# A change to a kernel

A Trainium2 kernel in Tile for eight cores. Each change is traced through the code before it is run; then its result is given, and at the end why.

## The inputs

From the reference program:

~~~python
kernel_name = 'mk_adj_resnorm_d2_adj_128_1c81bb'
~~~

The reference program's inputs, by name, type and shape, before any split over the cores:

~~~text
x: bfloat16 [2708, 128]
adj: bfloat16 [2708, 2708]
L0_gnn_msg_w: bfloat16 [128, 256]
L0_gnn_msg_b: bfloat16 [128]
L0_gnn_upd_w: bfloat16 [128, 256]
L0_gnn_upd_b: bfloat16 [128]
L0_gnn_ln_w: bfloat16 [128]
L0_gnn_ln_b: bfloat16 [128]
L1_gnn_Wq: bfloat16 [128, 128]
L1_gnn_bq: bfloat16 [128]
L1_gnn_Wk: bfloat16 [128, 128]
L1_gnn_bk: bfloat16 [128]
L1_gnn_Wv: bfloat16 [128, 128]
L1_gnn_bv: bfloat16 [128]
L1_gnn_Ws: bfloat16 [128, 128]
L1_gnn_bs: bfloat16 [128]
L1_gnn_Wb: bfloat16 [384, 1]
~~~

## The kernel

This version passes the check below. Parts that the changes do not touch are left out, as marked.

~~~python
import contextlib
import numpy as np
import ml_dtypes
import concourse.bass as bass
import concourse.tile as tile
from concourse import mybir
BF = mybir.dt.bfloat16
F32 = mybir.dt.float32
U16 = mybir.dt.uint16
I16 = mybir.dt.int16
I32 = mybir.dt.int32
U8 = mybir.dt.uint8
A = mybir.AluOpType
AX = mybir.AxisListType
ACT = mybir.ActivationFunctionType
N = 2708
D = 128
NC = 8
R = 339
P = 113
T = 3
LAST = N - R
# ... lines 23 to 25 left out
NSEG = 16
K = 24
NE = 8
E = NE * 128
ECAP = 1020
LMAX = 60.0
H, C = 4, 32
def input_shard_spec():
    return {}
def kernel(tc, ins, outs):
# ... lines 36 to 49 left out
    cparts = dict(
        ident=np.eye(128, dtype=f),
# ... lines 52 to 57 left out
        headsel=(pp[:, None] // C == np.arange(H)[None, :]).astype(f),
# ... lines 59 to 67 left out
    with contextlib.ExitStack() as es:
        cpool = es.enter_context(tc.sbuf_pool(name="cpool", bufs=1))
        wk = es.enter_context(tc.sbuf_pool(name="wk", bufs=2))
# ... lines 71 to 73 left out
        def small():
            return ps_s.tile([128, 512], F32, name="ps_small")
        def big():
            return ps_b.tile([128, 512], F32, name="ps_big")
        def acc():
            return ps_a.tile([128, 512], F32, name="ps_acc")
# ... lines 80 to 83 left out
        ones = cpool.tile([1, 128], BF, name="ones")
# ... lines 85 to 97 left out
        adjt = [a[0:P] for a in adjb]
# ... lines 99 to 115 left out
        nc.sync.dma_start(out=adjt[1][:, 0:8 * SEG], in_=adj_v[:, 1, 0:8 * SEG])
        nc.sync.dma_start(out=own[:], in_=own_d[bass.ds(pid, 1), :, :].rearrange("o p t -> (o p) t"))
        nc.sync.dma_start(out=xall[:, 2:7], in_=x[2 * R:7 * R, :].rearrange("(s p t) c -> p s t c", s=5, t=T))
        nc.sync.dma_start(out=adjt[1][:, 8 * SEG:N], in_=adj_v[:, 1, 8 * SEG:N])
        nc.sync.dma_start(out=xall[:, 7], in_=x[LAST:N, :].rearrange("(p t) c -> p t c", t=T))
        nc.sync.dma_start(out=xo[:], in_=x[bass.ds(base, R), :].rearrange("(p t) c -> p t c", t=T))
        nc.sync.dma_start(out=adjt[2][:], in_=adj_v[:, 2, :])
# ... lines 123 to 125 left out
        for i, n in enumerate(["L0_gnn_msg_b", "L0_gnn_upd_b", "L1_gnn_bq", "L1_gnn_bs", "L1_gnn_bk", "L1_gnn_bv"]):
            nc.sync.dma_start(out=brow[:, i], in_=ins[n][:].unsqueeze(0))
        nc.sync.dma_start(out=bcol[:, 0:1], in_=ins["L1_gnn_bk"][:].unsqueeze(1))
        nc.sync.dma_start(out=bcol[:, 1:2], in_=ins["L1_gnn_bv"][:].rearrange("(h c) -> c h", h=H).unsqueeze(2))
        nc.sync.dma_start(out=bcol[:, 2:3], in_=ins["L1_gnn_bq"][:].unsqueeze(1))
# ... lines 131 to 138 left out
        trii1 = cv["trii"][:, P - 1:P]
        ident, headsel = cv["ident"], cv["headsel"]
        steps = []
        def at(when, fn, *args):
            steps.append((when, len(steps), fn, args))
        def emit():
            for _, _, fn, args in sorted(steps, key=lambda e: e[:2]):
                fn(*args)
            steps.clear()
        V, S, G, PE = nc.vector, nc.scalar, nc.gpsimd, nc.tensor
        def lnorm_stats(src, name):
            st = wk.tile([P, nc.vector.BN_STATS_DIM], F32, name=name + "_st")
            mv = wk.tile([P, nc.vector.BN_AGGR_DIM], F32, name=name + "_mv")
            rs = wk.tile([P, 1], F32, name=name + "_rs")
            nc.vector.bn_stats(out=st[:], in_=src)
            nc.vector.bn_aggr(out=mv[:], in_=st[:])
# ... lines 155 to 166 stand in the diff
        MTa = [cpool.tile([128, NE, P], BF, name=f"MTa{t}") for t in range(T)]
        idxl = [cpool.tile([128, NE * 8], U16, name=f"idxl{t}") for t in range(T)]
        aii = [cpool.tile([P, 1], F32, name=f"aii{t}") for t in range(T)]
        dia = [cpool.tile([P, P], BF, name=f"dia{t}") for t in range(T)]
        W = 3 * K + 3
        tab = [cpool.tile([P, W], BF, name=f"tab{t}") for t in range(T)]
        rid = cpool.tile([P, 1], F32, name="rid")
        nc.gpsimd.iota(rid[:], pattern=[[0, 1]], base=1, channel_multiplier=1, allow_small_or_imprecise_dtypes=True)
        for t in range(T):
            nc.gpsimd.tensor_copy(out=tab[t][:, 3 * K + 2:3 * K + 3], in_=rid[:])
        cand = [cpool.tile([P, NSEG * 8], F32, name=f"cand{t}") for t in range(T)]
        deg = cpool.tile([P, T], F32, name="deg")
        ncap = cpool.tile([P, T], F32, name="ncap")
        sel = [cpool.tile([128, NE, 3], BF, name=f"sel{t}") for t in range(T)]
        selb = [cpool.tile([128, NE, W], BF, name=f"selb{t}") for t in range(T)]
        top = [cpool.tile([P, K], F32, name=f"top{t}") for t in range(T)]
        def halves(a, ty):
            return a[:].bitcast(ty).rearrange("p (k two) -> p k two", two=2)
        def key_copy(t, c0, c1, eng=S):
            (S.copy if eng is S else eng.tensor_copy)(out=halves(key[t], BF)[:, c0:c1, 1], in_=adjt[t][:, c0:c1])
        def seg_max(t, s):
            V.max(out=cand[t][:, 8 * s:8 * s + 8], in_=key[t][:, s * SEG:min(N, (s + 1) * SEG)])
        cnd = [cpool.tile([P, NSEG * 8], F32, name=f"cnd{t}") for t in range(T)]
        off = [cpool.tile([P, 2], F32, name=f"off{t}") for t in range(T)]
        dist = [cpool.tile([P, E], BF, name=f"dist{t}") for t in range(2)]
        po_t, kb_t, ohk_t, prod_t, rhs_t, pi_t, pq_t = {}, {}, {}, {}, {}, {}, {}
        def edge_chain(t, w):
            val = halves(top[t], BF)[:, :, 1]
            def c_cnd():
                V.scalar_tensor_tensor(out=cnd[t][:], in0=halves(cand[t], U16)[:, :, 0], scalar=own[:, t:t + 1], in1=cand[t][:], op0=A.not_equal, op1=A.mult)
# ... lines 197 to 200 left out
            def c_deg():
                vj = wk.tile([P, K], F32, name="vj")
                V.tensor_scalar(out=vj[:], in0=val, scalar1=0.0, scalar2=0.0, op0=A.is_gt, op1=A.add, accum_out=deg[:, t:t + 1])
            def c_pre():
                degb = wk.tile([P, 1], BF, name="degb")
                V.tensor_copy(out=degb[:], in_=deg[:, t:t + 1])
                po = po_t[t] = small()
# ... lines 208 to 223 left out
            def c_sel(h):
                pq = big()
# ... lines 226 to 246 left out
            def c_rhs():
                rhs2 = rhs_t[t] = wk.tile([128, 2, NE, 8], BF, name="rhs2")
                V.tensor_tensor(out=rhs2[:], in0=sel[t][:, :, 0:2].rearrange("p i b -> p b i").unsqueeze(3).to_broadcast([128, 2, NE, 8]),
                                in1=cv["maskg2"].rearrange("p (b g) -> p b g", b=2).unsqueeze(2).to_broadcast([128, 2, NE, 8]), op=A.mult)
            def c_idx():
                pi = small()
                for b in range(2):
                    PE.matmul(pi[:, 0:NE * 8], lhsT=cv["r16"], rhs=rhs_t[t][:, b].rearrange("p a b -> p (a b)"), start=(b == 0), stop=(b == 1))
                V.tensor_copy(out=idxl[t][:], in_=pi[:, 0:NE * 8])
# ... lines 256 to 278 left out
            at(w + 9.2, lambda: G.indirect_copy(G0[t][:, 0:ECAP], dT[:], idxl[t][:], True))
        def mt_build(t, h):
            pt = big()[:].bitcast(BF)
            for i in range(4):
                PE.transpose(pt[:, i * 114:i * 114 + P], M[t][:, (4 * h + i) * 128:(4 * h + i + 1) * 128], ident[0:P, 0:P])
            S.copy(out=MT[t][:, 4 * h:4 * h + 4], in_=pt[:, 0:4 * 114].rearrange("k (s p) -> k s p", s=4)[:, :, 0:P])
        def mta_build(t, eng, h0, h1):
            eng.tensor_tensor(out=MTa[t][:, h0:h1], in0=MT[t][:, h0:h1], in1=sel[t][:, h0:h1, 2].unsqueeze(2).to_broadcast([128, h1 - h0, P]), op=A.mult)
        def diagonal(t):
            cdj = wk.tile([P, NSEG * 8], F32, name="cdj")
# ... lines 289 to 317 stand in the diff
        aggT = cpool.tile([128, T, P], BF, name="aggT")
        x1 = cpool.tile([P, T, D], BF, name="x1")
        xb = cpool.tile([P, T, D], F32, name="xb")
        dT = cpool.tile([128, COLS], BF, name="dT")
        wT = cpool.tile([128, 4, 128], BF, name="wT")
        wvp = cpool.tile([128, 128], BF, name="wvp")
        bvp = cpool.tile([1, 128], BF, name="bvp")
        xoT = cpool.tile([128, R], BF, name="xoT")
        s_sb = cpool.tile([P, T, D], BF, name="s_sb")
        gd = cpool.tile([P, T, D], BF, name="gd")
        def weights(w):
            pw = small()[:].bitcast(BF)
            for i in range(2):
                PE.transpose(pw[:, i * 128:(i + 1) * 128], wmu[:, w, i * 128:(i + 1) * 128], ident)
            S.copy(out=wT[:, 2 * w:2 * w + 2].rearrange("p a b -> p (a b)"), in_=pw[:, 0:256])
        def own_xT():
            px = small()[:].bitcast(BF)
            for t in range(T):
                PE.transpose(px[:, t * 114:t * 114 + P], xo[:, t, :], ident[0:P, 0:P])
            S.copy(out=xoT[:].rearrange("k (t p) -> k t p", t=T), in_=px[:, 0:342].rearrange("k (t p) -> k t p", t=T)[:, :, 0:P])
        def own_s():
            psx = small()
            for t in range(T):
                o = psx[0:P, t * D:(t + 1) * D]
                PE.matmul(o, lhsT=xoT[:, t * P:(t + 1) * P], rhs=wT[:, 0], start=True, stop=False)
                PE.matmul(o, lhsT=ones[:, 0:P], rhs=brow[:, 0], start=False, stop=True)
            S.copy(out=s_sb[:].rearrange("p t d -> p (t d)"), in_=psx[0:P, 0:T * D])
        def own_d_msg():
            psd = small()
            for t in range(T):
                o = psd[0:P, t * D:(t + 1) * D]
                PE.matmul(o, lhsT=xoT[:, t * P:(t + 1) * P], rhs=wT[:, 0], start=True, stop=False)
                PE.matmul(o, lhsT=ones[:, 0:P], rhs=brow[:, 0], start=False, stop=False)
                PE.matmul(o, lhsT=xoT[:, t * P:(t + 1) * P], rhs=wT[:, 1], start=False, stop=True)
            S.activation(out=gd[:].rearrange("p t d -> p (t d)"), in_=psd[0:P, 0:T * D], func=ACT.Gelu)
        xt_t = {}
        def d_xT(s):
            pt = big()[:].bitcast(BF)
# ... lines 356 to 359 left out
        def d_rows(s, h):
            pd = big()
# ... lines 362 to 364 left out
        def w_prep():
            G.tensor_copy(out=wvp[:].rearrange("k (c h) -> k c h", h=H), in_=w1[:, 2].rearrange("k (h c) -> k c h", h=H))
            G.tensor_copy(out=bvp[:].rearrange("k (c h) -> k c h", h=H), in_=brow[:, 5].rearrange("k (h c) -> k c h", h=H))
        def x_bias():
# ... lines 369 to 374 left out
        def l0_msg(t, h):
            msg = pm_t[t, h] = wk.tile([128, 4, D], BF, name=f"msg{h}")
            pm = big()
            for i in range(4):
                j = 4 * h + i
                o = pm[:, i * D:(i + 1) * D]
                PE.matmul(o, lhsT=M[t][:, j * 128:(j + 1) * 128], rhs=s_sb[:, t], start=True, stop=False)
                PE.matmul(o, lhsT=G0[t][:, j * 128:(j + 1) * 128], rhs=ident, start=False, stop=True)
            S.activation(out=msg[:].rearrange("p a b -> p (a b)"), in_=pm[:], func=ACT.Gelu)
        def l0_agg(t, h):
            for i in range(4):
                PE.matmul(pa_t[t][:, 0:P], lhsT=pm_t[t, h][:, i], rhs=MTa[t][:, 4 * h + i], start=False, stop=(h == 1 and i == 3))
            if h == 1:
                S.copy(out=aggT[:, t], in_=pa_t[t][:, 0:P])
        h_t = [cpool.tile([P, D], F32, name=f"h{t}") for t in range(T)]
        st_t = {}
        def u_gelu(t):
            pu = small()
            o = pu[0:P, 0:D]
            PE.matmul(o, lhsT=xoT[:, t * P:(t + 1) * P], rhs=wT[:, 2], start=True, stop=False)
            PE.matmul(o, lhsT=ones[:, 0:P], rhs=brow[:, 1], start=False, stop=False)
            PE.matmul(o, lhsT=aggT[:, t], rhs=wT[:, 3], start=False, stop=True)
            S.activation(out=h_t[t][:], in_=o, func=ACT.Gelu)
        def u_add(t):
            V.tensor_tensor(out=h_t[t][:], in0=h_t[t][:], in1=xo[:, t], op=A.add)
        def u_stats(t, n):
            st = st_t[t, n] = wk.tile([P, V.BN_STATS_DIM], F32, name=f"st{n}")
            V.bn_stats(out=st[:], in_=h_t[t][:])
        def u_aggr(t, n):
            mv = st_t[t, n, "mv"] = wk.tile([P, V.BN_AGGR_DIM], F32, name=f"mv{n}")
            V.bn_aggr(out=mv[:], in_=st_t[t, n][:])
        def u_rstd(t, n):
            rs = st_t[t, n, "rs"] = wk.tile([P, 1], F32, name=f"rs{n}")
            G.tensor_scalar(out=rs[:], in0=st_t[t, n, "mv"][:, 1:2], scalar1=1e-5, scalar2=None, op0=A.add)
            G.tensor_tensor(out=rs[:], in0=rs[:], in1=pexp[0:P], op=A.pow)
        def u_ln1a(t):
            V.scalar_tensor_tensor(out=h_t[t][:], in0=h_t[t][:], scalar=st_t[t, 0, "mv"][:, 0:1], in1=bc[:, 0], op0=A.subtract, op1=A.mult)
        def u_ln1b(t):
            V.scalar_tensor_tensor(out=h_t[t][:], in0=h_t[t][:], scalar=st_t[t, 0, "rs"][:], in1=xb[:, t], op0=A.mult, op1=A.add)
        def u_ln2(t):
            V.tensor_scalar(out=x1[:, t], in0=h_t[t][:], scalar1=st_t[t, 1, "mv"][:, 0:1], scalar2=st_t[t, 1, "rs"][:], op0=A.subtract, op1=A.mult)
# ... lines 416 to 422 stand in the diff
            at(w + .9, l0_msg, t, 1)
            at(w + 1.7, l0_agg, t, 0)
            at(w + 2.3, l0_agg, t, 1)
# ... lines 426 to 432 stand in the diff
        pvd = cpool.tile([P, T, D + H], BF, name="pvd")
        zb = cpool.tile([P, T], F32, name="zb")
        xrh = cpool.tile([P, T, D], F32, name="xrh")
        xs = cpool.tile([P, T, D], F32, name="xs")
        wa = cpool.tile([P, D], F32, name="wa")
        wb = cpool.tile([P, D], F32, name="wb")
# ... lines 439 to 445 stand in the diff
        nb = cpool.tile([128, 4], BF, name="nb")
        nn = cpool.tile([H, 4], F32, name="nn")
        ex = cpool.tile([H, 4], F32, name="ex")
        V.memset(ex[:, 0:2], 0.125)
        V.memset(ex[:, 2:4], 0.5)
        lab = [cpool.tile([128, D], F32, name=f"lab{i}") for i in range(2)]
        labb = [cpool.tile([128, D], BF, name=f"labb{i}") for i in range(2)]
        lna = cpool.tile([128, 2], F32, name="lna")
        def lb_gram():
            pw = small()
            for i in range(2):
                PE.matmul(pw[:, i * D:(i + 1) * D], lhsT=w1[:, i], rhs=w1[:, i], start=True, stop=True)
            for i in range(2):
                S.copy(out=lab[i][:], in_=pw[:, i * D:(i + 1) * D])
        def lb_mask():
            blk = headsel.unsqueeze(2).to_broadcast([128, H, C])
            for i in range(2):
                G.tensor_tensor(out=labb[i][:].rearrange("p (h c) -> p h c", h=H), in0=lab[i][:].rearrange("p (h c) -> p h c", h=H), in1=blk, op=A.mult)
                b = bcol[:, 2 - 2 * i:3 - 2 * i]
                G.tensor_tensor(out=nb[:, 2 + i:3 + i], in0=b, in1=b, op=A.mult)
        def lb_square():
            pw = small()
            for i in range(2):
                PE.matmul(pw[:, i * D:(i + 1) * D], lhsT=labb[i][:], rhs=labb[i][:], start=True, stop=True)
            for i in range(2):
                S.activation(out=lab[i][:], in_=pw[:, i * D:(i + 1) * D], func=ACT.Square, accum_out=lna[:, i:i + 1])
            S.copy(out=nb[:, 0:2], in_=lna[:])
        def lb_norm():
            pw = small()
            PE.matmul(pw[0:H, 0:4], lhsT=headsel, rhs=nb[:], start=True, stop=True)
            S.copy(out=nn[:], in_=pw[0:H, 0:4])
        def lb_bound():
            G.tensor_tensor(out=nn[:], in0=nn[:], in1=ex[:], op=A.pow)
            G.tensor_scalar(out=nn[:, 0:2], in0=nn[:, 0:2], scalar1=float(np.sqrt(D)), scalar2=None, op0=A.mult)
            G.tensor_tensor(out=nn[:, 0:2], in0=nn[:, 0:2], in1=nn[:, 2:4], op=A.add)
            G.tensor_tensor(out=nn[:, 0:1], in0=nn[:, 0:1], in1=nn[:, 1:2], op=A.mult)
# ... lines 482 to 497 stand in the diff
            nc.vector.tensor_copy(out=blk[:], in_=headsel.unsqueeze(1).to_broadcast([128, C, H]))
            mean = sp.tile([128, 128], F32, name="sl_mean")
            nc.vector.memset(mean[:], 1.0 / D)
            cols = sp.tile([128, 8], BF, name="sl_cols")
            for i, n in enumerate(["L0_gnn_msg_b", "L0_gnn_upd_b", "L0_gnn_ln_w", "L0_gnn_ln_b", "L1_gnn_bq", "L1_gnn_bk", "L1_gnn_bv", "L1_gnn_bs"]):
                nc.sync.dma_start(out=cols[:, i:i + 1], in_=ins[n][:].unsqueeze(1))
            wbc = sp.tile([128, 3], BF, name="sl_wbc")
            nc.sync.dma_start(out=wbc[:], in_=ins["L1_gnn_Wb"][:, :].rearrange("(a k) o -> k (a o)", a=3))
            cf = sp.tile([128, 8], F32, name="sl_cf")
            nc.vector.tensor_copy(out=cf[:], in_=cols[:])
            gw = sp.tile([128, 2], F32, name="sl_gw")
            nc.vector.tensor_tensor(out=gw[:, 0:1], in0=wbc[:, 0:1], in1=wbc[:, 2:3], op=A.add)
            nc.vector.tensor_tensor(out=gw[:, 1:2], in0=wbc[:, 1:2], in1=wbc[:, 2:3], op=A.subtract)
            x1t, ab, dn = adjb
            kT, vT = keyb[0][:].bitcast(BF)[:, 0:N], keyb[0][:].bitcast(BF)[:, N:2 * N]
# ... lines 513 to 518 left out
            nc.vector.tensor_copy(out=dn[:, 0:7 * R], in_=dT[:, 0:7 * R])
            nc.vector.tensor_copy(out=dn[:, 7 * R:N], in_=dT[:, 7 * R + DUP:COLS])
            def col_norm(dst, src, tmp):
                pn = small()
                nc.tensor.matmul(pn[:, 0:1], lhsT=mean[:], rhs=src, start=True, stop=True)
                V.tensor_tensor(out=tmp[:, 0:1], in0=src, in1=pn[:, 0:1], op=A.subtract)
                V.tensor_tensor(out=tmp[:, 1:2], in0=tmp[:, 0:1], in1=tmp[:, 0:1], op=A.mult)
                nc.tensor.matmul(pn[:, 1:2], lhsT=mean[:], rhs=tmp[:, 1:2], start=True, stop=True)
                V.tensor_scalar(out=tmp[:, 1:2], in0=pn[:, 1:2], scalar1=1e-5, scalar2=None, op0=A.add)
                nc.gpsimd.tensor_tensor(out=tmp[:, 1:2], in0=tmp[:, 1:2], in1=pexp[:], op=A.pow)
                V.tensor_tensor(out=dst, in0=tmp[:, 0:1], in1=tmp[:, 1:2], op=A.mult)
            with tc.For_i(0, N, 1) as i:
                nc.sync.dma_start(out=ab[:], in_=adj[bass.ds(i, 1), :].rearrange("o c -> (o c)").partition_broadcast(128))
                nc.sync.dma_start(out=xc[:], in_=x[bass.ds(i, 1), :].rearrange("o c -> c o"))
                pu = small()
                nc.tensor.matmul(pu[:, 0:1], lhsT=wT[:, 0], rhs=xc[:], start=True, stop=True)
                V.tensor_tensor(out=cs[:, 0:1], in0=pu[:, 0:1], in1=cf[:, 0:1], op=A.add)
# ... lines 536 to 544 left out
                V.tensor_tensor(out=cs[:, 3:4], in0=cs[:, 3:4], in1=xc[:], op=A.add)
                col_norm(x1t[:, bass.ds(i, 1)], cs[:, 3:4], cs[:, 4:6])
            for c0 in range(0, N, 512):
                c1 = min(N, c0 + 512)
                for j, (dst, w) in enumerate(((kT, w1[:, 1]), (vT, wvp[:]))):
                    pk = big()
                    nc.tensor.matmul(pk[:, 0:c1 - c0], lhsT=w, rhs=x1t[:, c0:c1], start=True, stop=True)
                    V.tensor_scalar(out=dst[:, c0:c1], in0=pk[:, 0:c1 - c0], scalar1=bcf[:, j:j + 1], scalar2=None, op0=A.add)
            with tc.For_i(0, N, 1) as i:
                nc.sync.dma_start(out=ab[:], in_=adj[bass.ds(i, 1), :].rearrange("o c -> (o c)").partition_broadcast(128))
                V.tensor_copy(out=xc[:], in_=x1t[:, bass.ds(i, 1)])
                pu = small()
                nc.tensor.matmul(pu[:, 0:1], lhsT=w1[:, 0], rhs=xc[:], start=True, stop=True)
                nc.tensor.matmul(pu[:, 1:2], lhsT=w1[:, 3], rhs=xc[:], start=True, stop=True)
                V.tensor_scalar(out=cs[:, 0:1], in0=pu[:, 0:1], scalar1=cf[:, 4:5], scalar2=float(1.0 / np.sqrt(np.float32(C))), op0=A.add, op1=A.mult)
                V.tensor_tensor(out=cs[:, 1:2], in0=pu[:, 1:2], in1=cf[:, 7:8], op=A.add)
                V.tensor_scalar(out=qb[:], in0=blk[:].rearrange("p c h -> p (c h)"), scalar1=cs[:, 0:1], scalar2=None, op0=A.mult)
                V.tensor_scalar(out=big_b[:], in0=ab[:], scalar1=0.0, scalar2=-1e30, op0=A.is_equal, op1=A.mult)
                for c0 in range(0, N, 512):
                    c1 = min(N, c0 + 512)
                    pk = big()
                    nc.tensor.matmul(pk[:, 0:c1 - c0], lhsT=qb[:], rhs=kT[:, c0:c1], start=True, stop=True)
                    V.tensor_tensor(out=big_a[:, c0:c1], in0=pk[:, 0:c1 - c0], in1=big_b[:, c0:c1], op=A.add)
                V.tensor_reduce(out=cs[:, 2:3], in_=big_a[:], axis=AX.X, op=A.max)
                V.tensor_scalar(out=big_a[:], in0=big_a[:], scalar1=cs[:, 2:3], scalar2=None, op0=A.subtract)
                nc.scalar.activation(out=big_a[:], in_=big_a[:], func=ACT.Exp)
                V.scalar_tensor_tensor(out=big_b[:], in0=ab[:], scalar=0.0, in1=big_a[:], op0=A.not_equal, op1=A.mult, accum_out=cs[:, 3:4])
                V.scalar_tensor_tensor(out=big_a[:], in0=big_b[:], scalar=1.0, in1=vT[:], op0=A.mult, op1=A.mult, accum_out=cs[:, 4:5])
                V.tensor_scalar(out=cs[:, 3:4], in0=cs[:, 3:4], scalar1=1e-30, scalar2=None, op0=A.max)
                V.reciprocal(out=cs[:, 3:4], in_=cs[:, 3:4])
                V.tensor_tensor(out=cs[:, 4:5], in0=cs[:, 4:5], in1=cs[:, 3:4], op=A.mult)
                V.tensor_tensor(out=cs[:, 5:6], in0=cs[:, 4:5], in1=gw[:, 0:1], op=A.mult)
                V.scalar_tensor_tensor(out=cs[:, 5:6], in0=cs[:, 1:2], scalar=gw[:, 1:2], in1=cs[:, 5:6], op0=A.mult, op1=A.add)
                nc.tensor.matmul(pu[:, 2:3], lhsT=mean[:], rhs=cs[:, 5:6], start=True, stop=True)
                nc.scalar.activation(out=cs[:, 7:8], in_=pu[:, 2:3], func=ACT.Tanh, scale=0.5 * D)
                V.tensor_scalar(out=cs[:, 7:8], in0=cs[:, 7:8], scalar1=0.5, scalar2=0.5, op0=A.mult, op1=A.add)
                V.tensor_tensor(out=cs[:, 8:9], in0=cs[:, 1:2], in1=cs[:, 4:5], op=A.subtract)
                V.tensor_scalar(out=cs[:, 8:9], in0=cs[:, 8:9], scalar1=cs[:, 7:8], scalar2=cs[:, 4:5], op0=A.mult, op1=A.add)
# ... lines 583 to 663 stand in the diff
            G.tensor_copy(out=bcf[:], in_=bcol[:, 0:2])
        dum = cpool.tile([1, 1], F32, name="dum")
        V.memset(dum[:], 0.0)
        at(11.0, lambda: S.activation(out=dum[:], in_=dum[:], func=ACT.Gelu))
        at(12.0, weights, 0)
        at(12.3, weights, 1)
        for i, w in enumerate((12.7, 13.3, 14.0)):
            at(w, key_copy, 0, *CH[i])
        at(15.6, key_copy, 1, 0, 8 * SEG, S)
        at(17.5, key_copy, 1, 8 * SEG, N, G)
        at(20.5, key_copy, 2, 0, 8 * SEG, G)
# ... lines 675 to 754 stand in the diff
~~~

## The check

Each version is built for the chip and then run in the instruction-level simulator with its race detector on. The run must end, and the outputs must be finite and agree with the reference within bounds. A version can fail by a data race, a semaphore race, a deadlock, NaN or inf, wrong values, a read of memory that it has not written, or a refusal by the build. The simulator fills memory that was never written with NaN and refuses most reads of bytes that still belong to an earlier tile. Tile gives a tile its slot at its first write; tiles of one tag take their slots in the order in which the code first writes them, while other ready work may be reordered; a deadlock over slots is found when the kernel is built. The race detector takes semaphore waits and drains, with what follows from them, as order. Queue order serves between TensorE's matmuls and transposes, except in the row-tile case below; on another engine it does not order a compute instruction's write after an earlier compute instruction's read, whatever the distance. It also counts as data races, when nothing orders them, two engines on one PSUM bank and 32-partition quadrant, reads included; two matmuls from different row tiles of one tiling mode into one bank and quadrant; and two Pool instructions in which different Q7 cores both read or both write the same 16 partitions, the cores being counted from each operand's start partition. A wait on an engine's compute instruction covers its earlier compute instructions. Most reads of SBUF or PSUM bytes last written under another tensor's name are refused, padding included.

## Change 1, to the kernel above

~~~diff
--- before.py
+++ after.py
@@ -155,12 +155,10 @@
             nc.gpsimd.tensor_scalar(out=rs[:], in0=mv[:, 1:2], scalar1=1e-5, scalar2=None, op0=A.add)
             nc.gpsimd.tensor_tensor(out=rs[:], in0=rs[:], in1=pexp[0:P], op=A.pow)
             return mv, rs
-        fc = cpool.tile([P, T, 6], F32, name="fc")
         fj = cpool.tile([P, N], BF, name="fj")
         cneg = cpool.tile([128, 2], F32, name="cneg")
         nc.vector.memset(cneg[:, 1:2], -LMAX)
-        x1T = cpool.tile([128, T, P + 1], BF, name="x1T")
-        nc.vector.memset(x1T[:, :, P:P + 1], 0.0)
+        x1T = cpool.tile([128, T, P], BF, name="x1T")
         lflag = cpool.tile([H, 1], BF, name="lflag")
         M = [cpool.tile([P, E], BF, name=f"M{t}") for t in range(T)]
         MT = [cpool.tile([128, NE, P], BF, name=f"MT{t}") for t in range(T)]
@@ -289,29 +287,30 @@
             V.scalar_tensor_tensor(out=cdj[:], in0=halves(cand[t], U16)[:, :, 0], scalar=own[:, t:t + 1], in1=halves(cand[t], BF)[:, :, 1],
                                    op0=A.is_equal, op1=A.mult, accum_out=aii[t][:])
             S.mul(out=dia[t][:], in_=ident[0:P, 0:P], mul=aii[t][:])
-        fn = cpool.tile([P, T, 4], F32, name="fn")
+        NF = T * (4 + 3)
+        fl = cpool.tile([P, NF + 2 * T], F32, name="fl")
+        flb = cpool.tile([P, NF + 2 * T], BF, name="flb")
+        fs = cpool.tile([1, 2], F32, name="fs")
         def negatives(t, i):
-            S.activation(out=fj[:, 0:N // 4], in_=adjt[t][:, i * (N // 4):(i + 1) * (N // 4)], func=ACT.Relu, scale=-1.0, accum_out=fn[:, t, i:i + 1])
+            S.activation(out=fj[:, 0:N // 4], in_=adjt[t][:, i * (N // 4):(i + 1) * (N // 4)], func=ACT.Relu, scale=-1.0, accum_out=fl[:, 4 * t + i:4 * t + i + 1])
         def row_flags(t):
             cval = halves(cand[t], BF)[:, :, 1]
-            g = fc[:, t]
-            S.activation(out=fj[:, 0:NSEG], in_=cval[:, 7::8], func=ACT.Sign, accum_out=g[:, 0:1])
-            S.activation(out=fj[:, 0:NSEG * 8], in_=cval, func=ACT.Sign, accum_out=g[:, 1:2])
-            S.activation(out=g[:, 4:5], in_=aii[t][:], func=ACT.Sign)
-            S.activation(out=g[:, 3:4], in_=off[t][:, 1:2], func=ACT.Relu, scale=-1.0, bias=ncap[:, t:t + 1])
+            o = 4 * T + 3 * t
+            S.activation(out=fj[:, 0:NSEG], in_=cval[:, 7::8], func=ACT.Sign, accum_out=fl[:, o:o + 1])
+            S.activation(out=fj[:, 0:NSEG * 8], in_=cval, func=ACT.Sign, accum_out=fl[:, o + 1:o + 2])
+            S.activation(out=fl[:, o + 2:o + 3], in_=off[t][:, 1:2], func=ACT.Relu, scale=-1.0, bias=ncap[:, t:t + 1])
+            S.activation(out=fl[:, NF + t:NF + t + 1], in_=aii[t][:], func=ACT.Sign)
         def edge_caps():
             G.tensor_scalar(out=ncap[:], in0=deg[:], scalar1=-2.0 * ECAP, scalar2=None, op0=A.add)
-        def add_flags():
-            add = lambda o, a, b: G.tensor_tensor(out=o, in0=a, in1=b, op=A.add)
-            add(fn[:, :, 0:2], fn[:, :, 0:2], fn[:, :, 2:4])
-            add(fc[:, :, 2], fn[:, :, 0], fn[:, :, 1])
-            add(fc[:, :, 4], fc[:, :, 4], deg[:])
-            G.tensor_tensor(out=fc[:, :, 1], in0=fc[:, :, 1], in1=fc[:, :, 4], op=A.subtract)
-            add(fc[:, :, 0:2], fc[:, :, 0:2], fc[:, :, 2:4])
-            add(fc[:, :, 0], fc[:, :, 0], fc[:, :, 1])
-            add(fc[:, 0, 0:1], fc[:, 0, 0:1], fc[:, 1, 0:1])
-            add(fc[:, 0, 0:1], fc[:, 0, 0:1], fc[:, 2, 0:1])
-            S.activation(out=x1T[0:P, T - 1, P:P + 1], in_=fc[:, 0, 0:1], func=ACT.Sign)
+        def core_flag():
+            S.copy(out=fl[:, NF + T:NF + 2 * T], in_=deg[:])
+            S.activation(out=flb[:, 0:4 * T], in_=fl[:, 0:4 * T], func=ACT.Sign)
+            S.copy(out=flb[:, 4 * T:NF + 2 * T], in_=fl[:, 4 * T:NF + 2 * T])
+            pf = small()
+            PE.matmul(pf[0:1, 0:NF + 2 * T], lhsT=trii1[0:P], rhs=flb[:], start=True, stop=True)
+            S.activation(out=fj[0:1, 0:2 * T], in_=pf[0:1, NF:NF + 2 * T], func=ACT.Copy, scale=-1.0, accum_out=fs[:, 0:1])
+            S.activation(out=fj[0:1, 0:NF], in_=pf[0:1, 0:NF], func=ACT.Copy, accum_out=fs[:, 1:2])
+            S.activation(out=yo[0:1, 0, D:D + 1], in_=fs[:, 1:2], func=ACT.Sign, bias=fs[:, 0:1])
         G0 = [cpool.tile([128, E], BF, name=f"G0_{t}") for t in range(T)]
         for t in range(T):
             nc.vector.memset(G0[t][:, ECAP:E], 0.0)
@@ -416,7 +415,7 @@
         def u_out(t):
             pt = small()[:].bitcast(BF)
             PE.transpose(pt[:, 0:P], x1[:, t], ident[0:P, 0:P])
-            V.tensor_copy(out=x1T[:, t, 0:P], in_=pt[:, 0:P])
+            V.tensor_copy(out=x1T[:, t], in_=pt[:, 0:P])
         def layer0(t, w, u, r1, r2):
             at(w, l0_own, t)
             at(w + .1, l0_msg, t, 0)
@@ -426,7 +425,7 @@
             for when, fn_, a in ((u, u_gelu, ()), (u + .8, u_add, ()), (u + 1.1, u_stats, (0,)), (u + 1.45, u_aggr, (0,)), (r1, u_rstd, (0,)), (u + 1.75, u_ln1a, ()),
                                  (r1 + 1.0, u_ln1b, ()), (r1 + 1.4, u_stats, (1,)), (r1 + 1.75, u_aggr, (1,)), (r2, u_rstd, (1,)), (r2 + .9, u_ln2, ()), (r2 + 1.3, u_out, ())):
                 at(when, fn_, t, *a)
-        xg = cpool.tile([128, T, NC, P + 1], BF, name="xg")
+        xg = cpool.tile([128, T, NC, P], BF, name="xg")
         q = cpool.tile([P, T, D], BF, name="q")
         kvo = cpool.tile([P, T, 2 * D], BF, name="kvo")
         lii = cpool.tile([P, T, H], F32, name="lii")
@@ -439,7 +438,8 @@
         bcf = cpool.tile([128, 2], F32, name="bcf")
         kv = cpool.tile([128, COLS], F32, name="kv")
         kvb = kv[:].bitcast(BF).rearrange("k (s p t two) -> k s p t two", s=NC, t=T, two=2)
-        yo = cpool.tile([P, T, D], BF, name="yo")
+        yo = cpool.tile([P, T, D + 1], BF, name="yo")
+        V.memset(yo[:, :, D:D + 1], 0.0)
         G1 = [cpool.tile([128, E], F32, name=f"G1_{t}") for t in range(T)]
         for t in range(T):
             nc.vector.memset(G1[t][:, ECAP:E], 0.0)
@@ -482,16 +482,14 @@
         def lb_flag():
             S.activation(out=nn[:, 1:2], in_=nn[:, 0:1], func=ACT.Relu, bias=cneg[0:H, 1:2], scale=float(1.1 / np.sqrt(C)))
             S.activation(out=lflag[:], in_=nn[:, 1:2], func=ACT.Sign)
+        ff = cpool.tile([1, 2], F32, name="ff")
+        fi = cpool.tile([1, 1], I32, name="fi")
         def flag_count():
             pf = small()
-            nc.tensor.matmul(pf[0:1, 0:T * NC], lhsT=trii1, rhs=xg[:, :, :, P], start=True, stop=True)
-            nc.tensor.matmul(pf[0:1, T * NC:T * NC + 1], lhsT=trii1[0:H], rhs=lflag[:], start=True, stop=True)
-            ff = cpool.tile([1, 2], F32, name="ff")
-            fi = cpool.tile([1, 1], I32, name="fi")
-            fjj = cpool.tile([1, T * NC + 1], F32, name="fjj")
-            nc.scalar.activation(out=fjj[:], in_=pf[0:1, 0:T * NC + 1], func=ACT.Copy, accum_out=ff[:, 0:1])
-            nc.gpsimd.tensor_copy(out=fi[:], in_=ff[:, 0:1])
-            return fi
+            PE.matmul(pf[0:1, 0:NC], lhsT=trii1[0:P], rhs=yg[:, 0, :, D], start=True, stop=True)
+            PE.matmul(pf[0:1, NC:NC + 1], lhsT=trii1[0:H], rhs=lflag[:], start=True, stop=True)
+            S.activation(out=fj[0:1, 0:NC + 1], in_=pf[0:1, 0:NC + 1], func=ACT.Copy, accum_out=ff[:, 0:1])
+            G.tensor_copy(out=fi[:], in_=ff[:, 0:1])
         def dense_path():
             sp = cpool
             blk = sp.tile([128, C, H], F32, name="sl_blk")
@@ -583,81 +581,112 @@
                 V.tensor_tensor(out=cs[:, 8:9], in0=cs[:, 8:9], in1=xc[:], op=A.add)
                 col_norm(cb[:, 1:2], cs[:, 8:9], cs[:, 9:11])
                 nc.sync.dma_start(out=out[bass.ds(i, 1), :].rearrange("o c -> c o"), in_=cb[:, 1:2])
-        def own_rows(t):
+        def own_proj(t):
             pq = small()
             for i, (w, b) in enumerate(((w1[:, 0], brow[:, 2]), (w1[:, 1], brow[:, 4]), (wvp[:], bvp[:]), (w1[:, 3], brow[:, 3]))):
                 o = pq[0:P, i * D:(i + 1) * D]
-                nc.tensor.matmul(o, lhsT=x1T[:, t, 0:P], rhs=w, start=True, stop=False)
-                nc.tensor.matmul(o, lhsT=ones[:, 0:P], rhs=b, start=False, stop=True)
-            nc.scalar.mul(out=q[:, t], in_=pq[0:P, 0:D], mul=float(1.0 / np.sqrt(np.float32(C))))
-            nc.scalar.copy(out=kvo[:, t], in_=pq[0:P, D:3 * D])
-            nc.scalar.mul(out=xrh[:, t], in_=pq[0:P, 3 * D:4 * D], mul=0.5)
-            nc.gpsimd.tensor_tensor(out=xs[:, t], in0=xrh[:, t], in1=x1[:, t], op=A.add)
+                PE.matmul(o, lhsT=x1T[:, t], rhs=w, start=True, stop=False)
+                PE.matmul(o, lhsT=ones[:, 0:P], rhs=b, start=False, stop=True)
+            S.mul(out=q[:, t], in_=pq[0:P, 0:D], mul=float(1.0 / np.sqrt(np.float32(C))))
+            S.copy(out=kvo[:, t], in_=pq[0:P, D:3 * D])
+            S.mul(out=xrh[:, t], in_=pq[0:P, 3 * D:4 * D], mul=0.5)
+        def own_xs(t):
+            G.tensor_tensor(out=xs[:, t], in0=xrh[:, t], in1=x1[:, t], op=A.add)
+        def own_logit(t):
             lj = wk.tile([P, D], F32, name="lj")
-            nc.vector.tensor_tensor(out=lj[:], in0=q[:, t], in1=kvo[:, t, 0:D], op=A.mult)
-            nc.vector.tensor_reduce(out=lii[:, t], in_=lj[:].rearrange("p (h c) -> p h c", h=H), axis=AX.X, op=A.add)
-        def own_exp(t):
+            V.tensor_tensor(out=lj[:], in0=q[:, t], in1=kvo[:, t, 0:D], op=A.mult)
             pd = wk.tile([P, 1], F32, name="pd")
-            nc.vector.tensor_scalar(out=pd[:], in0=aii[t][:], scalar1=0.0, scalar2=-1e4, op0=A.is_equal, op1=A.mult)
-            nc.vector.tensor_scalar(out=lii[:, t], in0=lii[:, t], scalar1=pd[:], scalar2=None, op0=A.add)
-            nc.scalar.activation(out=pvd[:, t, D:D + H], in_=lii[:, t], func=ACT.Exp)
-            nc.vector.tensor_tensor(out=pvd[:, t, 0:D].rearrange("p (c h) -> p c h", h=H), in0=kvo[:, t, D:2 * D].rearrange("p (c h) -> p c h", h=H),
-                                    in1=pvd[:, t, D:D + H].unsqueeze(1).to_broadcast([P, C, H]), op=A.mult)
+            V.tensor_scalar(out=pd[:], in0=aii[t][:], scalar1=0.0, scalar2=-1e4, op0=A.is_equal, op1=A.mult)
+            V.tensor_reduce(out=lii[:, t], in_=lj[:].rearrange("p (h c) -> p h c", h=H), axis=AX.X, op=A.add)
+            V.tensor_scalar(out=lii[:, t], in0=lii[:, t], scalar1=pd[:], scalar2=None, op0=A.add)
+            S.activation(out=pvd[:, t, D:D + H], in_=lii[:, t], func=ACT.Exp)
+        def own_pv(t):
+            V.tensor_tensor(out=pvd[:, t, 0:D].rearrange("p (c h) -> p c h", h=H), in0=kvo[:, t, D:2 * D].rearrange("p (c h) -> p c h", h=H),
+                            in1=pvd[:, t, D:D + H].unsqueeze(1).to_broadcast([P, C, H]), op=A.mult)
             zj = wk.tile([P, D], F32, name="zj")
-            nc.vector.scalar_tensor_tensor(out=zj[:], in0=xrh[:, t], scalar=1.0, in1=wb[:], op0=A.mult, op1=A.mult, accum_out=zb[:, t:t + 1])
+            V.scalar_tensor_tensor(out=zj[:], in0=xrh[:, t], scalar=1.0, in1=wb[:], op0=A.mult, op1=A.mult, accum_out=zb[:, t:t + 1])
         def kv_table(t, h, split):
             s = slice(h * 4, (h + 1) * 4)
             for j, w in enumerate((w1[:, 1], wvp[:])):
                 pk = big()
-                PE.matmul(pk[:, 0:452], lhsT=w, rhs=xg[:, t, s, 0:P], start=True, stop=True)
+                PE.matmul(pk[:, 0:452], lhsT=w, rhs=xg[:, t, s], start=True, stop=True)
                 o, i = kvb[:, s, :, t, j], pk[:, 0:452].rearrange("k (s p) -> k s p", s=4)
                 if split and j:
                     V.tensor_scalar(out=o, in0=i, scalar1=bcf[:, j:j + 1], scalar2=None, op0=A.add)
                 else:
                     S.activation(out=o, in_=i, func=ACT.Identity, bias=bcf[:, j:j + 1])
         def layer1_gather(t):
-            nc.gpsimd.indirect_copy(G1[t][:, 0:ECAP], kv[:], idxl[t][:], True)
-        def layer1(t):
-            gb = G1[t][:].bitcast(BF).rearrange("p (c two) -> p c two", two=2)
-            pr = wk.tile([128, E], BF, name="pr")
-            for j in range(2):
-                pq = big()
-                nc.tensor.matmul(pq[:], lhsT=q[:, t], rhs=M[t][:, j * 512:(j + 1) * 512], start=True, stop=True)
-                nc.vector.tensor_tensor(out=pr[:, j * 512:(j + 1) * 512], in0=pq[:], in1=gb[:, j * 512:(j + 1) * 512, 0], op=A.mult)
+            G.indirect_copy(G1[t][:, 0:ECAP], kv[:], idxl[t][:], True)
+        qe = [cpool.tile([128, E], BF, name=f"qe{t}") for t in range(T)]
+        pr_t = [cpool.tile([128, E], BF, name=f"pr{t}") for t in range(2)]
+        pvp_t = [cpool.tile([128, NE, D + H], BF, name=f"pvp{t}") for t in range(2)]
+        pv_t, pl_t, o_t = {}, {}, {}
+        den_t = [cpool.tile([P, H], F32, name=f"den{t}") for t in range(T)]
+        ot_t = [cpool.tile([P, D], F32, name=f"ot{t}") for t in range(T)]
+        df_t = [cpool.tile([P, D], F32, name=f"df{t}") for t in range(T)]
+        o2_t = [cpool.tile([P, D], F32, name=f"o2{t}") for t in range(T)]
+        z_t = cpool.tile([P, T], F32, name="z_t")
+        def a_q(t, h):
+            pq = big()
+            PE.matmul(pq[:], lhsT=q[:, t], rhs=M[t][:, h * 512:(h + 1) * 512], start=True, stop=True)
+            S.copy(out=qe[t][:, h * 512:(h + 1) * 512], in_=pq[:])
+        def gcol(t):
+            return G1[t][:].bitcast(BF).rearrange("p (c two) -> p c two", two=2)
+        def a_prod(t, h):
+            r = slice(h * 512, (h + 1) * 512)
+            V.tensor_tensor(out=pr_t[t % 2][:, r], in0=qe[t][:, r], in1=gcol(t)[:, r, 0], op=A.mult)
+        def a_v(t, h):
+            pv = pv_t[t, h] = big()[:].bitcast(BF)
+            for i in range(4):
+                PE.transpose(pv[:, i * D:(i + 1) * D], gcol(t)[:, (4 * h + i) * 128:(4 * h + i + 1) * 128, 1], ident)
+        def a_logit(t, h):
             pl = small()
-            for i in range(NE):
-                nc.tensor.matmul(pl[:, i * H:(i + 1) * H], lhsT=pr[:, i * 128:(i + 1) * 128], rhs=headsel, start=True, stop=True)
-            pvp = wk.tile([128, NE, D + H], BF, name="pvp")
-            nc.scalar.activation(out=pvp[:, :, D:D + H], in_=pl[:, 0:NE * H].rearrange("p (a b) -> p a b", b=H), func=ACT.Exp)
-            for g0, g1 in ((0, 4), (4, 8)):
-                pv = big()[:].bitcast(BF)
-                for i in range(g0, g1):
-                    nc.tensor.transpose(pv[:, (i - g0) * D:(i - g0 + 1) * D], gb[:, i * 128:(i + 1) * 128, 1], ident)
-                n = g1 - g0
-                nc.vector.tensor_tensor(out=pvp[:, g0:g1, 0:D].rearrange("p a (c h) -> p a c h", h=H),
-                                        in0=pv[:, 0:n * D].rearrange("p (a c h) -> p a c h", a=n, h=H),
-                                        in1=pvp[:, g0:g1, D:D + H].unsqueeze(2).to_broadcast([128, n, C, H]), op=A.mult)
-            po = acc()
-            nc.tensor.matmul(po[0:P, 0:D + H], lhsT=ident[0:P, 0:P], rhs=pvd[:, t], start=True, stop=False)
-            for i in range(NE):
-                nc.tensor.matmul(po[0:P, 0:D + H], lhsT=MT[t][:, i], rhs=pvp[:, i], start=False, stop=(i == NE - 1))
-            den = wk.tile([P, H], F32, name="den")
-            nc.vector.tensor_scalar(out=den[:], in0=po[0:P, D:D + H], scalar1=1e-30, scalar2=None, op0=A.max)
-            nc.vector.reciprocal(out=den[:], in_=den[:])
-            o = wk.tile([P, D], F32, name="o")
-            nc.vector.tensor_tensor(out=o[:].rearrange("p (c h) -> p c h", h=H), in0=po[0:P, 0:D].rearrange("p (c h) -> p c h", h=H),
-                                    in1=den[:].unsqueeze(1).to_broadcast([P, C, H]), op=A.mult)
-            z = wk.tile([P, 1], F32, name="z")
+            for i in range(4):
+                j = 4 * h + i
+                PE.matmul(pl[:, i * H:(i + 1) * H], lhsT=pr_t[t % 2][:, j * 128:(j + 1) * 128], rhs=headsel, start=True, stop=True)
+            S.activation(out=pvp_t[t % 2][:, 4 * h:4 * h + 4, D:D + H], in_=pl[:, 0:4 * H].rearrange("p (a b) -> p a b", b=H), func=ACT.Exp)
+        def a_pv(t, h):
+            g = slice(4 * h, 4 * h + 4)
+            pvp = pvp_t[t % 2]
+            V.tensor_tensor(out=pvp[:, g, 0:D].rearrange("p a (c h) -> p a c h", h=H), in0=pv_t[t, h][:, 0:4 * D].rearrange("p (a c h) -> p a c h", a=4, h=H),
+                            in1=pvp[:, g, D:D + H].unsqueeze(2).to_broadcast([128, 4, C, H]), op=A.mult)
+        def a_own(t):
+            po = o_t[t] = acc()
+            PE.matmul(po[0:P, 0:D + H], lhsT=ident[0:P, 0:P], rhs=pvd[:, t], start=True, stop=False)
+        def a_out(t, h):
+            for i in range(4):
+                j = 4 * h + i
+                PE.matmul(o_t[t][0:P, 0:D + H], lhsT=MT[t][:, j], rhs=pvp_t[t % 2][:, j], start=False, stop=(j == NE - 1))
+        def a_den(t):
+            V.tensor_scalar(out=den_t[t][:], in0=o_t[t][0:P, D:D + H], scalar1=1e-30, scalar2=2.0, op0=A.max, op1=A.mult)
+        def a_rec(t):
+            V.reciprocal(out=den_t[t][:], in_=den_t[t][:])
+        def a_div(t):
+            V.tensor_tensor(out=ot_t[t][:].rearrange("p (c h) -> p c h", h=H), in0=o_t[t][0:P, 0:D].rearrange("p (c h) -> p c h", h=H),
+                            in1=den_t[t][:].unsqueeze(1).to_broadcast([P, C, H]), op=A.mult)
+        def a_gate(t):
             zj = wk.tile([P, D], F32, name="zj")
-            nc.vector.scalar_tensor_tensor(out=zj[:], in0=o[:], scalar=0.5, in1=wa[:], op0=A.mult, op1=A.mult, accum_out=z[:])
-            nc.scalar.activation(out=z[:], in_=z[:], func=ACT.Tanh, bias=zb[:, t:t + 1])
-            df = wk.tile([P, D], F32, name="df")
-            o2 = wk.tile([P, D], F32, name="o2")
-            nc.vector.scalar_tensor_tensor(out=df[:], in0=o[:], scalar=-0.5, in1=xrh[:, t], op0=A.mult, op1=A.add)
-            nc.vector.scalar_tensor_tensor(out=o2[:], in0=o[:], scalar=0.5, in1=xs[:, t], op0=A.mult, op1=A.add)
-            nc.vector.scalar_tensor_tensor(out=df[:], in0=df[:], scalar=z[:], in1=o2[:], op0=A.mult, op1=A.add)
-            mv, rs = lnorm_stats(df[:], "ln3")
-            nc.vector.tensor_scalar(out=yo[:, t], in0=df[:], scalar1=mv[:, 0:1], scalar2=rs[:], op0=A.subtract, op1=A.mult)
+            V.scalar_tensor_tensor(out=zj[:], in0=ot_t[t][:], scalar=1.0, in1=wa[:], op0=A.mult, op1=A.mult, accum_out=z_t[:, t:t + 1])
+            S.activation(out=z_t[:, t:t + 1], in_=z_t[:, t:t + 1], func=ACT.Tanh, bias=zb[:, t:t + 1])
+        def a_diff(t):
+            V.tensor_tensor(out=df_t[t][:], in0=xrh[:, t], in1=ot_t[t][:], op=A.subtract)
+        def a_sum(t):
+            V.tensor_tensor(out=o2_t[t][:], in0=xs[:, t], in1=ot_t[t][:], op=A.add)
+        def a_mix(t):
+            V.scalar_tensor_tensor(out=df_t[t][:], in0=df_t[t][:], scalar=z_t[:, t:t + 1], in1=o2_t[t][:], op0=A.mult, op1=A.add)
+        def a_stats(t):
+            st = st_t[t, 2] = wk.tile([P, V.BN_STATS_DIM], F32, name="st2")
+            V.bn_stats(out=st[:], in_=df_t[t][:])
+        def a_ln(t):
+            V.tensor_scalar(out=yo[:, t, 0:D], in0=df_t[t][:], scalar1=st_t[t, 2, "mv"][:, 0:1], scalar2=st_t[t, 2, "rs"][:], op0=A.subtract, op1=A.mult)
+        def layer1(t, w, r):
+            for dt_, fn_, a in ((.05, a_prod, (0,)), (.1, a_v, (0,)), (.2, a_v, (1,)), (.65, a_prod, (1,)), (.9, a_logit, (0,)), (1.0, a_own, ()), (1.45, a_pv, (0,)),
+                                (1.5, a_logit, (1,)), (1.95, a_out, (0,)), (2.1, a_pv, (1,)), (2.5, a_out, (1,)), (3.1, a_den, ()), (3.3, a_rec, ()),
+                                (3.5, a_div, ()), (3.85, a_gate, ()), (4.0, a_diff, ()), (4.2, a_sum, ()), (4.5, a_mix, ()), (4.9, a_stats, ()), (5.25, u_aggr, (2,))):
+                at(w + dt_, fn_, t, *a)
+            at(r, u_rstd, t, 2)
+            at(r + .9, a_ln, t)
+            at(r + 1.3, send_out, t)
         def gates():
             G.tensor_tensor(out=wa[:], in0=bc[:, 2], in1=bc[:, 4], op=A.add)
             G.tensor_tensor(out=wb[:], in0=bc[:, 3], in1=bc[:, 4], op=A.subtract)
@@ -675,80 +704,88 @@
         at(22.1, key_copy, 2, 8 * SEG, N, G)
         for s in range(NSEG):
             at(13.5 + .25 * s, seg_max, 0, s)
-            at(17.7 + .48 * s, seg_max, 1, s)
-            at(25.3 + .29 * s, seg_max, 2, s)
+            at(17.7 + .5 * s, seg_max, 1, s)
+            at(25.6 + .4 * s, seg_max, 2, s)
         edge_chain(0, 17.6)
-        edge_chain(1, 25.2)
-        edge_chain(2, 30.0)
+        edge_chain(1, 25.5)
+        edge_chain(2, 32.0)
         for w, fn_, a in ((16.8, d_xT, (0,)), (17.4, d_xT, (2,)), (18.0, d_rows, (0, 0)), (18.3, d_rows, (0, 1)), (18.7, d_xT, (4,)),
-                          (19.3, d_rows, (2, 0)), (19.6, d_rows, (2, 1)), (20.0, d_xT, (6,)), (20.6, d_rows, (4, 0)), (20.9, d_rows, (4, 1)),
-                          (21.2, own_xT, ()), (22.8, d_rows, (6, 0)), (23.1, d_rows, (6, 1)), (24.5, own_s, ()), (24.9, own_d_msg, ()),
-                          (23.7, w_prep, ()), (32.7, x_bias, ()), (33.8, gates, ()),
-                          (22.5, lb_gram, ()), (24.4, lb_mask, ()), (25.9, lb_square, ()), (27.0, lb_norm, ()), (34.2, lb_bound, ()), (37.0, lb_flag, ())):
+                          (19.3, d_rows, (2, 0)), (19.6, d_rows, (2, 1)), (20.0, d_xT, (6,)), (22.3, d_rows, (4, 0)), (23.3, d_rows, (4, 1)),
+                          (23.7, d_rows, (6, 0)), (24.0, d_rows, (6, 1)), (24.6, own_xT, ()), (27.0, own_s, ()), (27.5, own_d_msg, ()),
+                          (23.7, w_prep, ()), (24.5, x_bias, ()), (25.7, gates, ()),
+                          (42.0, lb_gram, ()), (44.5, lb_mask, ()), (47.3, lb_square, ()), (49.5, lb_norm, ()), (52.3, lb_bound, ()), (60.0, lb_flag, ())):
             at(w, fn_, *a)
-        at(27.3, diagonal, 0)
-        at(26.0, mt_build, 0, 0)
-        at(26.4, mt_build, 0, 1)
-        at(30.9, mta_build, 0, G, 0, NE)
-        layer0(0, 30.8, 33.6, 38.4, 43.3)
-        at(34.5, diagonal, 1)
-        at(36.2, mt_build, 1, 0)
-        at(36.6, mt_build, 1, 1)
-        at(39.4, mta_build, 1, V, 0, 4)
-        at(39.9, mta_build, 1, V, 4, NE)
-        layer0(1, 38.4, 41.2, 44.0, 46.0)
-        at(39.6, diagonal, 2)
-        at(40.2, mt_build, 2, 0)
-        at(40.7, mt_build, 2, 1)
-        at(41.5, mta_build, 2, V, 0, 4)
-        at(42.0, mta_build, 2, V, 4, NE)
-        layer0(2, 43.2, 46.0, 47.8, 49.7)
-        for i in range(4):
-            at((27.2, 27.9, 28.6, 31.4)[i], negatives, 0, i)
-            at((36.0, 37.0, 37.7, 38.3)[i], negatives, 1, i)
-            at(41.1 + .6 * i, negatives, 2, i)
-        at(43.2, edge_caps)
-        for t in range(T):
-            at(45.2, row_flags, t)
-        at(46.4, add_flags)
+        at(29.9, diagonal, 0)
+        at(28.0, mt_build, 0, 0)
+        at(28.2, mt_build, 0, 1)
+        at(30.7, mta_build, 0, G, 0, NE)
+        layer0(0, 30.7, 33.9, 37.7, 39.5)
+        at(34.3, diagonal, 1)
+        at(34.5, mt_build, 1, 0)
+        at(34.7, mt_build, 1, 1)
+        at(35.6, mta_build, 1, V, 0, 4)
+        at(37.4, mta_build, 1, V, 4, NE)
+        layer0(1, 38.2, 41.0, 44.4, 46.2)
+        at(41.6, diagonal, 2)
+        at(41.2, mt_build, 2, 0)
+        at(41.4, mt_build, 2, 1)
+        at(41.9, mta_build, 2, V, 0, 4)
+        at(42.4, mta_build, 2, V, 4, NE)
+        layer0(2, 44.4, 47.1, 48.9, 50.7)
+        yg = cpool.tile([P, T, NC, D + 1], BF, name="yg")
         with tc.manual_schedule(), contextlib.ExitStack() as ces:
             cc = None
-            def open_cc():
+            def open_cc(shared):
                 nonlocal cc
-                cc = ces.enter_context(tc.collective(replica_groups=[list(range(NC))], shared_outs=[xg[:]], sems=T))
+                ces.close()
+                cc = ces.enter_context(tc.collective(replica_groups=[list(range(NC))], shared_outs=[shared], sems=T))
             def send(t):
                 cc.remote_dma_broadcast_einops(xg[:, t], x1T[:, t], remote_sem=cc.sems[t], repeat="R k p -> S k R p")
             def recv(t):
                 cc.wait_inc(cc.sems[t], 16, acquire=[xg[:, t]])
-            at(45.0, open_cc)
-            at(45.3, send, 0)
-            at(48.1, send, 1)
-            at(51.3, send, 2)
-            at(47.75, recv, 0)
-            at(50.6, recv, 1)
-            at(53.3, recv, 2)
-            for h in range(2):
-                at(48.0 + h, kv_table, 0, h, False)
-                at(50.7 + h, kv_table, 1, h, False)
-                at(53.4 + h, kv_table, 2, h, True)
-            at(51.5, own_rows, 0)
-            at(52.0, own_rows, 1)
-            at(55.0, own_rows, 2)
-            for t in range(T):
-                at(56.0 + .1 * t, layer1_gather, t)
-                at(56.0 + 1. * t, own_exp, t)
-            emit()
-            fi = flag_count()
-        yg = cpool.tile([P, T, NC, D], BF, name="yg")
-        with tc.collective(replica_groups=[list(range(NC))], shared_outs=[yg[:]], sems=T) as cc:
-            for t in range(T):
-                layer1(t)
+            def send_out(t):
                 cc.remote_dma_broadcast_einops(yg[:, t], yo[:, t], remote_sem=cc.sems[t], repeat="R p c -> S p R c")
-            for t in range(T):
+            def recv_out(t):
                 cc.wait_inc(cc.sems[t], 16, acquire=[yg[:, t]])
                 p0 = -(-(DUP - t) // T)
-                nc.sync.dma_start(out=out[0:7 * R, :].rearrange("(s p t) c -> p s t c", s=7, t=T)[:, :, t], in_=yg[:, t, 0:7])
-                nc.scalar.dma_start(out=out[LAST:N, :].rearrange("(p t) c -> p t c", t=T)[p0:P, t], in_=yg[p0:P, t, 7])
-        fv = nc.values_load(fi[0:1, 0:1], min_val=0, max_val=T * NC * 128)
+                nc.sync.dma_start(out=out[0:7 * R, :].rearrange("(s p t) c -> p s t c", s=7, t=T)[:, :, t], in_=yg[:, t, 0:7, 0:D])
+                nc.sync.dma_start(out=out[LAST:N, :].rearrange("(p t) c -> p t c", t=T)[p0:P, t], in_=yg[p0:P, t, 7, 0:D])
+            at(43.9, open_cc, xg[:])
+            at(44.45, send, 0)
+            at(48.2, send, 1)
+            at(52.4, send, 2)
+            at(48.25, recv, 0)
+            at(51.6, recv, 1)
+            at(54.2, recv, 2)
+            for h in range(2):
+                at(48.3 + h, kv_table, 0, h, False)
+                at(51.7 + h, kv_table, 1, h, False)
+                at(54.3 + .1 * h, kv_table, 2, h, True)
+            at(52.5, own_proj, 0)
+            at(53.0, own_proj, 1)
+            at(55.5, own_proj, 2)
+            z = 57.0
+            for t in range(T):
+                at((53.0, 53.4, 56.9)[t], own_xs, t)
+                at((53.5, 53.9, 56.2)[t], own_logit, t)
+                at(56.9 + .4 * t, own_pv, t)
+                at(z + 3.9 * t, layer1_gather, t)
+                for h in range(2):
+                    at(z + .2 + 1.0 * t + .5 * h, a_q, t, h)
+                for i in range(4):
+                    at(z + 3.2 + .05 * i + (0, 3.6, 7.6)[t], negatives, t, i)
+                at(z + 7.4, row_flags, t)
+            at(56.8, edge_caps)
+            at(z + 7.5, core_flag)
+            e = z + 11.7
+            at(e - .1, lambda: open_cc(yg[:]))
+            layer1(0, z + 3.9, e + .1)
+            layer1(1, z + 7.8, e + 1.6)
+            layer1(2, e, e + 5.5)
+            for t in range(T):
+                at(e + 8. + t, recv_out, t)
+            at(e + 12., flag_count)
+            emit()
+        fv = nc.values_load(fi[0:1, 0:1], min_val=0, max_val=NC + H)
         with tc.If(fv > 0):
             dense_path()
~~~

### Trace

1. The hunks, in the diff's order.
 - `fc` goes; `x1T` becomes [128, T, P] and loses its flag column and memset.
 - `fn` and `add_flags` go. `fl` [P, 27] F32, `flb` [P, 27] BF and `fs` [1, 2] arrive (NF = 21). `negatives` and `row_flags` write columns of `fl`; `core_flag` reduces them by matmul into `yo[0:1, 0, D:D+1]`.
 - `u_out` writes all of `x1T[:, t]`; `xg` loses its flag column.
 - `yo` becomes [P, T, D+1] and its last column is memset to zero.
 - `flag_count` reads `yg[:, 0, :, D]` and `lflag`.
 - `own_rows`, `own_exp` and `layer1` become timed steps with new cpool tiles (`qe`, `pr`, `pvp`, `den`, `ot`, `df`, `o2`, `z_t`).
 - The schedule times move, and both collectives go through `open_cc` inside one manual schedule.

2. Flag arithmetic. Columns 0..11 of `fl` hold negatives (`4*t+i`), 12..20 hold row flags (`o = 12 + 3t`, three each), 21..23 hold Sign of `aii`, 24..26 hold `deg`. That makes 27, equal to NF + 2T. `core_flag` sums 0..20 positively and 21..26 with scale -1. Nonzero candidate count minus `deg` minus the diagonal is zero on a good row, so the formula is that of the old `add_flags`, now summed over the whole core. The candidate, diagonal and `deg` counts are at most 128, exact in BF. The matmul output is F32 [1, 27] in one PSUM bank. Operands are legal: S reads PSUM, and `lhsT` and `rhs` both have P rows.

3. Layout of layer 0's broadcast. `u_out` writes all 113 columns of `x1T[:, t]`, `send` copies 128 x 113, and `kv_table` reads `xg[:, t, s]`, 4 x 113 = 452 columns, as `pk[:, 0:452]`. No reader of column P remains in the printed lines.

4. Does each layer 0 stage follow its producer?
 - For t=0, `mta_build` at 30.7 precedes `l0_agg` at 32.4; the gather is at 17.6 + 9.2 = 26.8, before `l0_msg` at 30.8; `u_out` comes at 39.5 + 1.3 = 40.8 and `send` at 44.45.
 - For t=1, gather 34.7, message 38.3, gelu 41.0 after `l0_agg` at 40.5, out 47.5, send 48.2.
 - For t=2, gather 41.2, message 44.5, gelu 47.1 after 46.7, out 52.0, send 52.4.
 - `diagonal` at 29.9, 34.3 and 41.6 comes before `l0_own` at 30.7, 38.2 and 44.4.

 These orders hold. The step that writes `M` inside `edge_chain` is in left-out lines.

5. When are the columns of `fl` written, compared with `core_flag`? `emit` runs the steps in the order of `sorted(steps, key=lambda e: e[:2])`, that is, by time and then registration. With z = 57.0, the line is `at(z + 3.2 + .05 * i + (0, 3.6, 7.6)[t], negatives, t, i)`.
 - t=0: 60.2, 60.25, 60.3, 60.35, columns 0..3.
 - t=1: 63.8 to 63.95, columns 4..7.
 - t=2: 57 + 3.2 + 7.6 = 67.8 to 67.95, columns 8..11.

 `row_flags` for all three t stands at z + 7.4 = 64.4, after `edge_caps` at 56.8. It fills columns 12..23. `at(z + 7.5, core_flag)` stands at 64.5.

6. So `core_flag` is issued at 64.5 and `negatives(2, 0..3)` at 67.8, later in the code's order. Its second instruction is `S.activation(out=flb[:, 0:4 * T], in_=fl[:, 0:4 * T], func=ACT.Sign)`, which reads columns 0..11. Is anything else a writer of columns 8..11? `fl` is created by `cpool.tile([P, NF + 2 * T], F32, name="fl")` with no memset. The other writers in the printed lines are `row_flags` (12..23) and the copy of `deg` to 24..26. `negatives(2, i)` is the only writer of 8..11.

7. Could the dependency tracking put the later writes first? The tracking follows the order of the code: the read is first, so the four later activations are ordered as writes after that read. The whole emission is under `tc.manual_schedule()`, and both are on ScalarE, whose queue the Trainium skill's PSUM page describes as strict FIFO. Nothing moves the write in front of the read. The tile `fl` has already been written in part, so it has its slot and the read is let through to run time.

8. What the read finds: four fp32 columns on 113 partitions that no instruction has written, which the simulator holds as NaN. The Sign result would enter `flb`, the matmul, `fs`, and the flag column of `yo` sent to every core. This is the same on every core and every schedule. The data do not matter to it.

9. The remaining places. `lb_flag` at 60.0 follows `lb_bound` at 52.3 and precedes `flag_count` at e + 12 = 80.7. `send_out(0)` is at e + 1.4 = 70.1, after `core_flag`'s write of `yo`. `recv_out(0)` at e + 8 = 76.7 acquires `yg[:, 0]` before `flag_count` reads it.
 - Layer 1 for t=0 runs from 60.9: `a_own` 61.9, `a_div` 64.4; t=1 takes its accumulator at 65.8.
 - Two `big` tiles are live between `a_v` at 61.1 and `a_pv` at 62.35; the last `a_q` is at 59.7. No third request falls there.
 - `st2`/`mv2` for t=2 (73.6, 73.95) come after `a_ln(0)` at 69.7 has let go of the first slot.
 - The second `open_cc` at 68.6 closes the first collective long after `recv(2)` at 54.2.

 None of these shows a fault. The buffer counts of the PSUM pools are left out.

10. Weighing. The one finding is certain: `core_flag` at z + 7.5 consumes `negatives(2, *)` placed at z + 10.8 and after. It is met before the output collective. Because the bytes were never written, the run should stop on that read. If that read were let through, a NaN on the way would follow at once. The forecast is a failure by a read of unwritten memory.

Verdict before the run: it reads memory that it has not written, or goes out of bounds (chance of passing: 3 in 100).

### Result

The version read memory that it had not written, or went out of bounds.

~~~text
concourse.bass_interp.WorkerFailure: Worker process crashed during simulation: 1 (exit code 1), 2 (exit code 1), 3 (exit code 1), 4 (exit code 1), 5 (exit code 1), 6 (exit code 1), 7 (exit code 1), 8 (exit code 1)
Worker 1 raised RuntimeError: Attempt to read data for sbuf tensor fl_224 (id: 73) accessed memory that's partially uninitialized
(The other workers' errors are in this exception's `raised`, and on stderr.)
~~~

## Trying a fix

Steps 5 and 6 found this fault. The tensor in "fl_224" is `fl`, "partially uninitialized": `core_flag` at `z + 7.5` reads `fl[:, 0:4 * T]`, whose columns 8..11 `negatives(2, i)` writes from `z + 10.8`. With the other steps left where they stand, the repair must put that read after 67.95 and before `send_out(0)` at 70.1.

~~~diff
--- before.py
+++ after.py
@@ -777,5 +777,5 @@
                 at(z + 7.4, row_flags, t)
             at(56.8, edge_caps)
-            at(z + 7.5, core_flag)
+            at(z + 11.2, core_flag)
             e = z + 11.7
             at(e - .1, lambda: open_cc(yg[:]))
~~~

`core_flag` now stands at 68.2, behind the last `negatives(2, 3)` at 67.95 and `row_flags` at 64.4, so all 27 columns of `fl` are written. Its column of `yo` is still written before `send_out(0)` at 70.1. It takes one `small()` tile after the logits of t=1 and before those of t=2, with its readers issued at once. The remaining risk is a fault in the output collective or `flag_count`, which the crash came too early to test. Chance of passing: 84 in 100.

The patched version passed the check.

The pass confirms that nothing else in the new order fails the check, the output collective and `flag_count` included; the patched version was not run on a chip. Moving `core_flag` to 68.2 cures the fault: all three row tiles' negatives are now summed. It keeps the whole change and gives up only the earlier place of `core_flag`, which now stands 0.4 before the second `open_cc`. No other printed place needs mending.

## Why change 1 failed

`emit` runs the steps by their time numbers, and Tile takes dependencies from that order, so a read placed before a writer does not wait for that writer. This comes from the `sorted` line and from the check's refusal of unwritten memory. Before the change, the last `negatives(2, i)` stood at 42.9 and `add_flags` at 46.4.

On a chip (not run) the same order would sum whatever bytes lay in the four columns, and the true negatives of that row tile would never reach the flag that selects `dense_path`. So a chip would be harmed too.

The trace in hindsight. The forecast was right, by the true cause. Steps 5 and 6 decided it, and their times and their search for another writer hold, as do the 27 columns of step 2 and the 452 of step 3.

Step 1 is loose in one place: `own_rows` and `own_exp` were already placed with `at` before the change, and only `layer1` was not. Step 2 is loose where it calls the formula that of the old `add_flags`: `core_flag` takes the Sign of each negatives sum and adds up the core before the last Sign, while `add_flags` added the sums themselves and took one Sign per partition.

The result settles step 7: the read is let through to run time, where it stops. Step 4 left the writer of `M`, and step 9 the PSUM pool counts, to left-out lines; the patched version shows neither of these failing there.

To carry over. When steps are sorted by time numbers and the numbers change, compute the time of each writer of the bytes that a step reads, for the last index as well, and compare it with the time of the reader.
